# A change to a kernel

A Trainium2 kernel in raw Bass. Each change is traced through the code before it is run; then its result is given, and at the end why.

## The inputs

From the reference program:

~~~python
kernel_name = 'mk_adj_resnorm_d2_adj_r2_2bbd15'
~~~

The reference program's inputs, by name, type and shape:

~~~text
x: float32 [16, 512, 256]
adj: int32 [16, 512, 512]
L0_gnn_attn_w: float32 [3, 512]
L0_gnn_attn_b: float32 [3]
L0_gnn_W1: float32 [3, 256, 1024]
L0_gnn_b1: float32 [3, 1024]
L0_gnn_W2: float32 [3, 1024, 256]
L0_gnn_b2: float32 [3, 256]
L0_gnn_g1: float32 [3, 256]
L0_gnn_beta1: float32 [3, 256]
L0_gnn_g2: float32 [3, 256]
L0_gnn_beta2: float32 [3, 256]
L1_gnn_W_proj: float32 [256, 256]
L1_gnn_W_att: float32 [8, 64]
L1_gnn_b_att: float32 [8]
~~~

## The kernel

This version passes the check below. Parts that the changes do not touch are left out, as marked.

~~~python
from contextlib import ExitStack
import concourse.bass as bass
from concourse import mybir
F32 = mybir.dt.float32
BF16 = mybir.dt.bfloat16
I32 = mybir.dt.int32
ALU = mybir.AluOpType
ACT = mybir.ActivationFunctionType
AX = mybir.AxisListType
RMAX = bass.bass_isa.ReduceOp.max
P = 128
GRAPHS, N, D = 16, 512, 256
LAYERS, FF, HEADS, HD = 3, 1024, 8, 32
T = N // P
DT = D // P
FT = FF // P
PAIRS = GRAPHS // 2
SLOTS = 2 * LAYERS
EPS = 1e-5
# ... lines 20 to 37 stand in the diff
class Counts:
    def __init__(self):
        self.n, self.turn, self.value = {name: START.get(name, 0) for name in GAIN}, None, 0
    def skip(self, name, k=1):
        self.n[name] += k
# ... lines 43 to 45 left out
    def due(self, name, k=1, count=True):
        self.value = self(name, k)
        n = self.n[name]
        if not count:
            self.n[name] -= k
        assert n > 0 or self.turn is None, name
        return n > 0
def pairs(eng, c, body):
    body(0)
    before = dict(c.n)
# ... lines 56 to 69 left out
def heads_of(k, l1):
    if not l1:
        return []
    first = sum(HEADS_IN_SLOT[:k])
    return [((first + i) // HEADS, (first + i) % HEADS) for i in range(HEADS_IN_SLOT[k])]
def build(nc, x, adj, attn_w, attn_b, w1, b1, w2, b2, g1, beta1, g2, beta2, w_proj, w_att, b_att, out,
          scr_n, scr_t):
    ctx = ExitStack()
    with ctx:
        def sb(name, shape, dt=F32):
            return ctx.enter_context(nc.sbuf_tensor(name, shape, dt))
        def pb(name, shape, dt=F32):
            return ctx.enter_context(nc.psum_tensor(name, shape, dt))
        w1_sb = sb("w1_sb", [P, LAYERS, DT, FF])
        w2_sb = sb("w2_sb", [P, LAYERS, FT, D])
# ... lines 85 to 88 left out
        be1_col = cols[:, LAYERS * DT:2 * LAYERS * DT].rearrange("p (l t) -> p l t", l=LAYERS)
# ... lines 90 to 92 left out
        g2_row = sb("g2_row", [P, LAYERS, D])
        be2_row = sb("be2_row", [P, LAYERS, D])
# ... lines 95 to 97 left out
        ident = sb("ident", [P, P])
        ident_b = sb("ident_b", [P, P], BF16)
        mhalf = sb("mhalf", [P, T])
        xin = [sb(f"xin{s}", [P, T, D + 1]) for s in range(2)]
        xs = [sb(f"xs{s}", [P, T, D + 1]) for s in range(2)]
        mask_n = [sb(f"mask_n{s}", [P, T, N], BF16) for s in range(2)]
        mask_t = [sb(f"mask_t{s}", [P, T, N], BF16) for s in range(2)]
        hT = sb("hT", [P, DT, N])
        G = sb("G", [P, FT, N])
        y_att = sb("y_att", [P, T, D])
        y_ffn = sb("y_ffn", [P, T, D])
        x0r = sb("x0r", [P, T, D])
# ... lines 110 to 113 left out
        t1_tmp = sb("t1_tmp", [P, T, N], BF16)
        l1n = sb("l1n", [P, T, N], BF16)
        l1t = sb("l1t", [P, T, N], BF16)
        l1x = [sb(f"l1x{s}", [P, T, D]) for s in range(2)]
        xp = sb("xp", [P, T, HEADS, HD + 1])
        o1 = sb("o1", [P, T, D])
        outb = sb("outb", [P, T, D])
        prob0 = sb("prob0", [P, T, N])
# ... lines 122 to 127 left out
        raw1 = sb("raw1", [P, T, 2 * HEADS])
        s1 = sb("s1", [P, T, HEADS])
        t12 = sb("t12", [P, T, HEADS])
        tneg = sb("tneg", [P, HEADS])
        tall = sb("tall", [P, HEADS])
        tmin = sb("tmin", [P, HEADS])
        mx = sb("mx", [P, T])
# ... lines 135 to 152 stand in the diff
            return ctx.enter_context(nc.semaphore(name))
        s_const, s_wts, s_setup, s_init, s_idn = sem("const"), sem("wts"), sem("setup"), sem("init"), sem("idn")
        s_colT, s_cols = sem("colT"), sem("cols")
        s_xin = [sem("xin0"), sem("xin1")]
        s_x0r, s_adj, s_l1ld = sem("x0r"), sem("adj"), sem("l1ld")
        s_scrn, s_scrt, s_outst = sem("scrn"), sem("scrt"), sem("outst")
        s_mprep, s_mT, s_mTe = sem("mprep"), sem("mT"), sem("mTe")
# ... lines 160 to 166 stand in the diff
        s_tneg, s_tall = sem("tneg"), sem("tall")
        s_x1, s_out = sem("x1"), sem("out")
# ... lines 169 to 176 stand in the diff
            return dram.rearrange("(g s) p n -> g s p n", s=2)[p, s]
        def is_turn(p, n):
            return isinstance(p, int) and p == n
        def state(s, l):
            return xin[s] if l == 0 else xs[s]
        def probs(kind, head):
            return prob0 if kind == 0 else prob1[head % 2]
        def rows(table, l):
            return table[:, l, :].unsqueeze(1).broadcast_to([P, T, D])
        @block.sync
        def _(sp):
            c = Counts()
            def load_x(p, s):
                sp.dma_start(xin[s][:, :, 0:D], nodes(x, p, s)).then_inc(s_xin[s], 16)
            def load_adj(p, s):
                sp.dma_start(adj_sb[:], nodes(adj, p, s)).then_inc(s_adj, 16)
            def bcast(dst, src):
                sp.dma_start(dst, src.partition_broadcast(P)).then_inc(s_const, 16)
            def rows_in(src, at, n):
                column(col_rows[at:at + n, :], src.rearrange("l (t p) -> (l t) p", p=P))
            def column(dst, src):
                sp.dma_start(dst, src).then_inc(s_const, 16)
            def masks(p, s, then_adj=None):
                sp.wait_ge(s_mprep, c("mprep"))
# ... lines 201 to 204 left out
                sp.wait_ge(s_mTe, c("mTe", T))
                sp.sem_inc(s_passed, 1)
                sp.dma_start(flat(scr_t, p, s), t1_tmp[:].rearrange("p t n -> p (t n)")).then_inc(s_scrt, 16)
            def load_x0(p, s):
                sp.wait_ge(s_x1, c("x1"))
                sp.sem_inc(s_passed, 1)
                sp.dma_start(x0r[:], nodes(x, p, s)).then_inc(s_x0r, 16)
            def load_l1(p, s, sent=True):
# ... lines 213 to 217 left out
                sp.wait_ge(s_av1e, c("av1e", HEADS))
# ... lines 219 to 221 left out
            def store_out(p, s):
                sp.wait_ge(s_out, c("out"))
                sp.sem_inc(s_passed, 1)
                sp.dma_start(nodes(out, p, s), outb[:]).then_inc(s_outst, 16)
# ... lines 226 to 241 left out
            for l in range(LAYERS):
                sp.dma_start(w1_sb[:, l], w1[l].rearrange("(t p) f -> p t f", p=P)).then_inc(s_wts, 16)
                sp.dma_start(w2_sb[:, l], w2[l].rearrange("(t p) f -> p t f", p=P)).then_inc(s_wts, 16)
# ... lines 245 to 247 left out
            sp.wait_ge(s_av0e, c("av0e", T))
# ... lines 249 to 252 left out
            def body(p):
                first, last = is_turn(p, 0), is_turn(p, PAIRS - 1)
# ... lines 255 to 257 left out
                if first:
                    sp.dma_start(x0r[:], nodes(x, p, 0)).then_inc(s_x0r, 16)
# ... lines 260 to 262 left out
                sp.wait_ge(s_av0e, c("av0e", T))
# ... lines 264 to 286 left out
        def _(pool):
            c = Counts()
            nc.gpsimd.memset(ident[:], 0.0).then_inc(s_idn, 1)
            nc.gpsimd.memset(ident_b[:], 0.0).then_inc(s_idn, 1)
            nc.gpsimd.memset(mhalf[:], -0.5).then_inc(s_idn, 1)
            pool.wait_ge(s_idn, 3)
            for m in (ident, ident_b):
                nc.gpsimd.affine_select(out=m[:], in_=m[:], compare_op=ALU.not_equal, fill=1.0, base=0,
# ... lines 295 to 303 stand in the diff
                nc.gpsimd.tensor_tensor(h, h, rows(g1_row, l), ALU.mult).then_inc(s_hmul, 1)
                pool.wait_ge(s_hmul, c("hmul"))
                nc.gpsimd.tensor_tensor(h, h, rows(be1_row, l), ALU.add).then_inc(s_hres, 1)
            def least_targets():
                pool.wait_ge(s_tneg, c("tneg"))
# ... lines 309 to 318 stand in the diff
                    (s, l), (s2, l2) = slot_of(k)
                    if not (first and k == 0):
                        finish((k - 1) % SLOTS // 2)
                    residual(s, l)
# ... lines 323 to 336 stand in the diff
            c.skip("max", -2)
            c.skip("av0", -T)
            c.skip("av1", -2)
            c.skip("scrt", -16)
            act.wait_ge(s_colT, 1)
            nc.scalar.copy(cols[:], ffn[0][:, 0:COLS]).then_inc(s_cols, 1)
            act.wait_ge(s_cols, 1)
            def exps(kind, head=None):
                if kind == 0:
                    if c.due("av0", T):
                        act.wait_ge(s_av0, c.value)
                    t, t2 = raw0[:, 1, :], col0[:, 1, :]
                else:
                    if c.due("av1"):
                        act.wait_ge(s_av1, c.value)
                    t, t2 = raw1[:, :, HEADS + head], t12[:, :, head]
                for half in range(2):
                    tiles = range(half * T // 2, (half + 1) * T // 2)
                    if half == 0:
                        act.wait_ge(s_rrow, c("rrow"))
                    for j in tiles:
                        nc.scalar.activation(probs(kind, head)[:, j, :], rrow[0][:], ACT.Exp, bias=t[:, j:j + 1])
                    if half == 0:
                        act.wait_ge(s_rrow, c("rrow"))
                    if c.due("max"):
                        act.wait_ge(s_max, c.value)
# ... lines 363 to 383 stand in the diff
                        act.wait_ge(s_av1, c.value)
                act.wait_ge(s_x1T, c("x1T"))
                nc.scalar.copy(x1T[:, dt, :], av1[:]).then_inc(s_x1Te, 1)
            def values_out(t):
                act.wait_ge(s_proj, c("proj"))
                nc.scalar.copy(xp[:, t, :, 0:HD], av1[:, 0:D].rearrange("p (h k) -> p h k", h=HEADS))
                nc.scalar.copy(raw1[:, t, :], av1[:, D:D + 2 * HEADS]).then_inc(s_xpe, 1)
            def graph_begins():
                for dt in range(DT):
                    state_out(dt)
                for t in range(T):
                    values_out(t)
# ... lines 396 to 421 stand in the diff
                    exps(1, head)
        @block.vector
        def _(dve):
            c = Counts()
# ... lines 426 to 432 stand in the diff
                dve.wait_ge(s_dch, c("dch"))
                dve.sem_inc(s_passed, 1)
                for t in range(T):
# ... lines 436 to 447 stand in the diff
                    dve.wait_ge(s_scrn, c.value)
                v.tensor_scalar(m0[:], adj_sb[:], 0.0, None, ALU.is_gt).then_inc(s_dch, 1)
                dve.wait_ge(s_dch, c("dch"))
                v.tensor_scalar(mask_n[s][:], m0[:], -1.0, BIG, ALU.add, ALU.mult)
                v.tensor_reduce(rmax[:], m0[:], AX.X, ALU.max).then_inc(s_dch, 1)
                dve.wait_ge(s_dch, c("dch"))
                v.tensor_scalar(rmax[:], rmax[:], 0.0, None, ALU.is_le).then_inc(s_dch, 1)
                dve.wait_ge(s_dch, c("dch"))
                for t in range(T):
                    v.tensor_scalar(m1[:, t, :], m0[:, t, :], rmax[:, t:t + 1], None, ALU.max)
                for t in range(T):
                    last = v.scalar_tensor_tensor(dge[:, t, :], adj_sb[:, t, t * P:(t + 1) * P], 0.0, ident_b[:],
                                                  ALU.is_ge, ALU.mult)
                last.then_inc(s_dch, 1)
                dve.wait_ge(s_dch, c("dch"))
                for t in range(T):
                    last = v.tensor_tensor(m0[:, t, t * P:(t + 1) * P], m0[:, t, t * P:(t + 1) * P], dge[:, t, :],
                                           ALU.max)
                last.then_inc(s_mprep, 1)
            def scores(s, l):
                if l == 0:
                    dve.wait_ge(s_xin[s], c(f"xin{s}", 16))
                for a in range(2):
                    for t in range(T):
                        last = v.tensor_tensor_reduce(out=junk2[:, t, a, :], in0=state(s, l)[:, t, 0:D], in1=aw_row[:, l, a, :],
                                                      scale=1.0, scalar=0.0, op0=ALU.mult, op1=ALU.add,
                                                      accum_out=raw0[:, a, t:t + 1])
                last.then_inc(s_st, 1)
                dve.wait_ge(s_st, c("st"))
                v.tensor_scalar(col0[:, 0, :], raw0[:, 0, :], ab_row[:, l:l + 1], None, ALU.add)
                v.tensor_scalar(col0[:, 1, :], raw0[:, 1, :], SLOPE, None, ALU.mult).then_inc(s_dch, 1)
                dve.wait_ge(s_dch, c("dch"))
            def row_maxima(kind, s=None, head=None):
                mask = mask_n[s] if kind == 0 else l1n
                src = col0[:, 0, :] if kind == 0 else s1[:, :, head]
                least = -3.0e38 if kind == 0 else tmin[:, head:head + 1]
                dve.wait_ge(s_trow, c("trow"))
                dve.sem_inc(s_passed, 1)
                for t in range(T):
                    last = v.tensor_tensor_reduce(out=junk[:, t, :], in0=trow[:], in1=mask[:, t, :], scale=1.0,
                                                  scalar=least, op0=ALU.add, op1=ALU.max, accum_out=mx[:, t:t + 1])
                last.then_inc(s_ttr, 1)
                dve.wait_ge(s_ttr, c("ttr"))
                if kind == 0:
                    v.tensor_tensor(mx[:], mx[:], raw0[:, 1, :], ALU.max).then_inc(s_dch, 1)
                    dve.wait_ge(s_dch, c("dch"))
                v.tensor_tensor(z[:], mx[:], src, ALU.add).then_inc(s_dch, 1)
                dve.wait_ge(s_dch, c("dch"))
                v.scalar_tensor_tensor(mrow[:], z[:], SLOPE, z[:], ALU.mult, ALU.max).then_inc(s_dch, 1)
                dve.wait_ge(s_dch, c("dch"))
                v.tensor_tensor(rcol[kind][:, 0, :], src, mrow[:], ALU.subtract)
                v.scalar_tensor_tensor(rcol[kind][:, 1, :], src, SLOPE, mrow[:], ALU.mult,
                                       ALU.subtract).then_inc(s_rcol, 1)
            def combine(kind, s=None, head=None):
                p = probs(kind, head)
                mask = mask_t[s] if kind == 0 else l1t
                for half in range(2):
                    j = slice(half * T // 2, (half + 1) * T // 2)
                    dve.wait_ge(s_exp, c("exp"))
                    v.tensor_tensor(p[:, j, :], p[:, j, :], e2[:, half], ALU.max).then_inc(s_max, 1)
# ... lines 508 to 542 stand in the diff
                                ALU.add).then_inc(s_dch, 1)
                dve.wait_ge(s_dch, c("dch"))
                v.tensor_scalar(t12[:], raw1[:, :, HEADS:], SLOPE, None, ALU.mult)
                v.tensor_reduce(tmin[:], raw1[:, :, HEADS:].rearrange("p t h -> p h t"), AX.X, ALU.min).then_inc(s_dch, 1)
                dve.wait_ge(s_dch, c("dch"))
                v.tensor_scalar(tneg[:], tmin[:], -1.0, None, ALU.mult).then_inc(s_tneg, 1)
                dve.wait_ge(s_tall, c("tall"))
                v.tensor_scalar(tmin[:], tall[:], -1.0, None, ALU.mult).then_inc(s_dch, 1)
                dve.wait_ge(s_dch, c("dch"))
            def head_out(head):
                dve.wait_ge(s_av1, c("av1"))
                v.reciprocal(rec[:], av1_h[:, :, HD]).then_inc(s_dch, 1)
                dve.wait_ge(s_dch, c("dch"))
                v.tensor_tensor(o1[:, :, head * HD:(head + 1) * HD], av1_h[:, :, 0:HD],
                                rec[:].unsqueeze(2).broadcast_to([P, T, HD]), ALU.mult).then_inc(s_av1e, 1)
            def graph_ends(s):
                dve.wait_ge(s_av1e, c("av1e", HEADS))
                v.scalar_tensor_tensor(o1[:], o1[:], 0.0, l1x[s][:], ALU.max, ALU.add).then_inc(s_dch, 1)
# ... lines 561 to 567 stand in the diff
            v.memset(xp[:, :, :, HD:HD + 1], 1.0).then_inc(s_init, 1)
            dve.wait_ge(s_idn, 5)
            make_masks(0)
            dve.wait_ge(s_const, 16 * CONSTS)
            watt = o1[:, 0:2, :].rearrange("p a d -> p (a d)").rearrange("p (h a k) -> p h a k", h=HEADS, a=2)
            prod = y_att[:, 0, :].rearrange("p (h k) -> p h k", h=HEADS)
            for dt in range(DT):
                for a in range(2):
                    v.tensor_tensor(prod, wp_sb[:, dt, 0:D].rearrange("p (h k) -> p h k", h=HEADS),
                                    watt[:, :, a, :], ALU.mult).then_inc(s_dch, 1)
                    dve.wait_ge(s_dch, c("dch"))
                    v.tensor_reduce(wp_sb[:, dt, D + a * HEADS:D + (a + 1) * HEADS], prod, AX.X, ALU.add).then_inc(s_dch, 1)
                    dve.wait_ge(s_dch, c("dch"))
            v.tensor_tensor(be1_row[:], be1_row[:], y_ffn[:, 0:LAYERS, :], ALU.add).then_inc(s_setup, 1)
            scores(0, 0)
            row_maxima(0, 0)
            make_masks(1)
            dve.wait_ge(s_mTe, c("mTe", T))
# ... lines 586 to 592 stand in the diff
                    (s, l), (s2, l2) = slot_of(k)
                    heads = heads_of(k, not first)
                    att = not (last and k == SLOTS - 1)
# ... lines 596 to 611 stand in the diff
                        row_maxima(1, head=heads[0][1])
                    if att:
# ... lines 614 to 648 stand in the diff
                for head in range(HEADS):
                    if head + 1 < HEADS:
                        row_maxima(1, head=head + 1)
                    combine(1, head=head)
                    head_out(head)
                graph_ends(s)
# ... lines 655 to 665 stand in the diff
                for t in range(T):
                    last = te.transpose(row[:, t * P:(t + 1) * P], col[:, t:t + 1].broadcast_to([P, P]), ident[:])
                return last
            def target_row(kind, head=None):
                if kind == 0:
                    pe.wait_ge(s_st, c("st"))
                if c.due("ttr"):
                    pe.wait_ge(s_ttr, c.value)
                spread(trow, raw0[:, 1, :] if kind == 0 else raw1[:, :, HEADS + head]).then_inc(s_trow, 1)
            def exp_rows(kind):
                pe.wait_ge(s_rcol, c("rcol"))
                if c.due("exp", 2):
                    pe.wait_ge(s_exp, c.value)
                for a in range(2):
                    spread(rrow[a], rcol[kind][:, a, :]).then_inc(s_rrow, 1)
# ... lines 681 to 694 stand in the diff
                if head == 0:
                    pe.wait_ge(s_xpe, c("xpe"))
                pe.wait_ge(s_prob, c("prob", 2))
                if c.due("av1e"):
                    pe.wait_ge(s_av1e, c.value)
                for t in range(T):
                    for j in range(T):
# ... lines 702 to 747 stand in the diff
                    pe.wait_ge(s_x1, c("x1"))
                    if c.due("av1e", count=False):
                        pe.wait_ge(s_av1e, c.value)
                else:
                    pe.wait_ge(s_x1Te, c("x1Te"))
                for t in range(T):
                    last = te.transpose(av1[:, t * P:(t + 1) * P], l1x[s][:, t, dt * P:(dt + 1) * P], ident[:])
                last.then_inc(s_x1T, 1)
            def project(t):
                if t == 0:
                    pe.wait_ge(s_x1Te, c("x1Te"))
                else:
                    pe.wait_ge(s_xpe, c("xpe"))
# ... lines 761 to 768 left out
            te.transpose(ffn[0][:, 0:COLS], col_rows[:], ident[0:COLS, 0:COLS]).then_inc(s_colT, 1)
# ... lines 770 to 777 left out
            pe.wait_ge(s_wts, 16 * 2 * LAYERS)
            def body(p):
                first, last = is_turn(p, 0), is_turn(p, PAIRS - 1)
                for k in range(SLOTS):
                    (s, l), (s2, l2) = slot_of(k)
                    heads = heads_of(k, not first)
# ... lines 784 to 834 stand in the diff
            for s in range(2):
                for dt in range(DT):
                    state_in(s, dt)
                for t in range(T):
                    project(t)
                if c.due("xpe", count=False):
                    pe.wait_ge(s_xpe, c.value)
                target_row(1, 0)
                exp_rows(1)
# ... lines 844 to 866 left out
~~~

## The check

Each version is built for the chip and then run in the instruction-level simulator with its race detector on. The run must end, and the outputs must be finite and agree with the reference within bounds. A version can fail by a data race, a semaphore race, a deadlock, NaN or inf, wrong values, a read of memory that it has not written, or a refusal by the build. The simulator fills memory that was never written with NaN and refuses most reads of bytes that still belong to an earlier tile.

## Change 1, to the kernel above

~~~diff
--- before.py
+++ after.py
@@ -20,18 +20,19 @@
 SLOPE = 0.2
 BIG = float(2 ** 100)
 HEADS_IN_SLOT = [3, 3, 2, 3, 3, 2]
-FFN_BANKS = 3
-USES = 2 + FT + T
+BANKS = 2
+PARTS = 2
 UNITS = SLOTS + 2 * HEADS
-DVE_STEPS = SLOTS * (2 + 3 + 1 + 1 + 3 + T) + 2 * HEADS * 3 + 2 * (1 + 2 + 4) + 2 * (3 + 1 + 2)
+DVE_STEPS = SLOTS * (2 + 3 + 1 + 1 + 2 + T) + 2 * HEADS * 3 + 2 * (1 + 2 + 4) + 2 * (3 + 1 + 2)
+ATTENDED, FED, RESIDUAL, LAST = range(4)
 COLS = LAYERS * (2 * DT + FT)
 CONSTS = 13
 GAIN = dict(
     trow=UNITS, ttr=UNITS, rcol=UNITS, rrow=2 * UNITS, exp=2 * UNITS, max=2 * UNITS, prob=2 * UNITS,
     av0=SLOTS * T, av0e=SLOTS * T, hT=SLOTS * DT, hTe=SLOTS * DT, ff1=SLOTS * FT, gelu=SLOTS * FT,
-    ff2=SLOTS * T, ff2e=SLOTS * T, hn=SLOTS, hres=SLOTS, x=SLOTS, st=SLOTS,
+    ff2=SLOTS * PARTS, ff2e=SLOTS * PARTS, hn=SLOTS, hres=SLOTS, x=SLOTS, st=SLOTS,
     av1=2 * HEADS, av1e=2 * HEADS, x1T=2 * DT, x1Te=2 * DT, proj=2 * T, xpe=2 * T,
-    tneg=2, tall=2, mprep=2, mT=2 * T, mTe=2 * T, x1=2, out=2, ve=2 * SLOTS + 4, rstd=2 * SLOTS + 4, hmul=SLOTS,
+    tneg=2, tall=2, mprep=2, mT=2 * T, mTe=2 * T, x1=2, out=2, ve=2 * SLOTS + 4, rstd=2 * SLOTS + 4, shift=SLOTS + 2, hmul=SLOTS,
     xin0=16, xin1=16, x0r=32, adj=32, l1ld=64, scrn=32, scrt=32, outst=32, dch=DVE_STEPS,
 )
 START = dict(av1=2, av1e=1, outst=16)
@@ -135,18 +136,19 @@
         z = sb("z", [P, T])
         mrow = sb("mrow", [P, T])
         rcol = [sb(f"rcol{k}", [P, 2, T]) for k in range(2)]
+        rec0 = sb("rec0", [P, T])
         rec = sb("rec", [P, T])
         rmax = sb("rmax", [P, T])
         stats = sb("stats", [P, T, 6])
         mv = sb("mv", [P, T, 2])
-        veps = sb("veps", [P, T])
-        rstd = sb("rstd", [P, T])
-        ffn = [pb(f"ffn{i}", [P, N]) for i in range(FFN_BANKS)]
+        veps, rstd, nmean, shift = ([sb(f"{name}{i}", [P, T]) for i in range(4)]
+                                    for name in ("veps", "rstd", "nmean", "shift"))
+        ffn = [pb(f"ffn{i}", [P, N]) for i in range(BANKS)]
         trow = pb("trow", [P, N])
         rrow = [pb(f"rrow{i}", [P, N]) for i in range(2)]
-        av0 = pb("av0", [P, N])
+        av0 = [pb(f"av0_{i}", [P, N]) for i in range(BANKS)]
         av1 = pb("av1", [P, N])
-        mT_ps = av0[:, :].bitcast(BF16).rearrange("p (m t i) -> p m t i", m=2, t=T)
+        mT_ps = [b[:, :].bitcast(BF16).rearrange("p (m t i) -> p m t i", m=2, t=T) for b in av0]
         av1_h = av1[:, 0:T * (HD + 1)].rearrange("p (t k) -> p t k", t=T)
         x1T = prob1[0][:, 0:DT, :]
         def sem(name):
@@ -160,7 +162,7 @@
         s_st, s_trow, s_ttr, s_rcol, s_rrow = sem("st"), sem("trow"), sem("ttr"), sem("rcol"), sem("rrow")
         s_exp, s_max, s_prob = sem("exp"), sem("max"), sem("prob")
         s_av0, s_av0e, s_av1, s_av1e = sem("av0"), sem("av0e"), sem("av1"), sem("av1e")
-        s_ve, s_rstd = sem("ve"), sem("rstd")
+        s_ve, s_rstd, s_shift = sem("ve"), sem("rstd"), sem("shift")
         s_hn, s_hT, s_hTe, s_ff1, s_gelu = sem("hn"), sem("hT"), sem("hTe"), sem("ff1"), sem("gelu")
         s_ff2, s_ff2e, s_hmul, s_hres, s_x = sem("ff2"), sem("ff2e"), sem("hmul"), sem("hres"), sem("x")
         s_x1T, s_x1Te, s_proj, s_xpe = sem("x1T"), sem("x1Te"), sem("proj"), sem("xpe")
@@ -169,8 +171,6 @@
         s_dch = sem("dch")
         s_passed = sem("passed")
         block = ctx.enter_context(nc.Block())
-        def ffn_bank(k, use):
-            return ffn[(k * USES + use) % FFN_BANKS]
         def nodes(dram, p, s):
             return dram.rearrange("(g s) (t p) d -> g s p t d", s=2, p=P)[p, s]
         def flat(dram, p, s):
@@ -295,9 +295,14 @@
                                         pattern=[[-1, P]], channel_multiplier=1).then_inc(s_idn, 1)
             pool.wait_ge(s_const, 16 * CONSTS)
             pool.wait_ge(s_setup, 1)
-            def inverse_deviation():
+            def inverse_deviation(which):
                 pool.wait_ge(s_ve, c("ve"))
-                nc.gpsimd.tensor_tensor(rstd[:], veps[:], mhalf[:], ALU.pow).then_inc(s_rstd, 1)
+                nc.gpsimd.tensor_tensor(rstd[which][:], veps[which][:], mhalf[:], ALU.pow).then_inc(s_rstd, 1)
+                if which not in (ATTENDED, RESIDUAL):
+                    c.skip("rstd")
+                else:
+                    pool.wait_ge(s_rstd, c("rstd"))
+                    nc.gpsimd.tensor_tensor(shift[which][:], nmean[which][:], rstd[which][:], ALU.mult).then_inc(s_shift, 1)
             def residual(s, l):
                 h = xs[s][:, :, 0:D]
                 pool.wait_ge(s_hT, c("hT", DT))
@@ -309,10 +314,10 @@
                 pool.sem_inc(s_passed, 1)
                 nc.gpsimd.partition_all_reduce(tall[:], tneg[:], P, RMAX).then_inc(s_tall, 1)
             def finish(l):
-                inverse_deviation()
+                inverse_deviation(FED)
                 if l == LAYERS - 1:
-                    inverse_deviation()
-            inverse_deviation()
+                    inverse_deviation(RESIDUAL)
+            inverse_deviation(ATTENDED)
             def body(p):
                 first, last = is_turn(p, 0), is_turn(p, PAIRS - 1)
                 for k in range(SLOTS):
@@ -323,14 +328,14 @@
                     if k in (0, 3) and not first:
                         least_targets()
                     if not (last and k == SLOTS - 1):
-                        inverse_deviation()
+                        inverse_deviation(ATTENDED)
                     if k in (2, 5) and not first:
-                        inverse_deviation()
+                        inverse_deviation(LAST)
             pairs(pool, c, body)
             finish(LAYERS - 1)
             for s in range(2):
                 least_targets()
-                inverse_deviation()
+                inverse_deviation(LAST)
         @block.scalar
         def _(act):
             c = Counts()
@@ -363,21 +368,27 @@
                     for j in tiles:
                         last = nc.scalar.activation(e2[:, half, j % 2, :], rrow[1][:], ACT.Exp, bias=t2[:, j:j + 1])
                     last.then_inc(s_exp, 1)
-            def transposed(k, dt, l):
+            def transposed(dt, l):
                 act.wait_ge(s_hT, c("hT"))
-                nc.scalar.activation(hT[:, dt, :], ffn_bank(k, dt)[:], ACT.Identity, bias=be1_col[:, l, dt:dt + 1],
+                nc.scalar.activation(hT[:, dt, :], av0[dt][:], ACT.Identity, bias=be1_col[:, l, dt:dt + 1],
                                      scale=g1_col[:, l, dt:dt + 1]).then_inc(s_hTe, 1)
-            def gelu(k, l, f):
+            def gelu(l, f):
                 act.wait_ge(s_ff1, c("ff1"))
-                nc.scalar.activation(G[:, f, :], ffn_bank(k, 2 + f)[:], ACT.Gelu,
+                nc.scalar.activation(G[:, f, :], ffn[f % BANKS][:], ACT.Gelu,
                                      bias=b1_col[:, l, f:f + 1]).then_inc(s_gelu, 1)
             def masks(s):
                 if c.due("scrt", 16):
                     act.wait_ge(s_scrt, c.value)
                 for i in range(T):
                     act.wait_ge(s_mT, c("mT"))
-                    nc.scalar.copy(mask_t[s][:, :, i * P:(i + 1) * P], mT_ps[:, 0])
-                    nc.scalar.copy(t1_tmp[:, :, i * P:(i + 1) * P], mT_ps[:, 1]).then_inc(s_mTe, 1)
+                    nc.scalar.copy(mask_t[s][:, :, i * P:(i + 1) * P], mT_ps[i % BANKS][:, 0])
+                    nc.scalar.copy(t1_tmp[:, :, i * P:(i + 1) * P], mT_ps[i % BANKS][:, 1]).then_inc(s_mTe, 1)
+            def normalise(which, src, dst, done):
+                act.wait_ge(s_shift, c("shift"))
+                for t in range(T):
+                    last = nc.scalar.activation(dst[:, t, 0:D], src[:, t, :], ACT.Identity, bias=shift[which][:, t:t + 1],
+                                                scale=rstd[which][:, t:t + 1])
+                last.then_inc(done, 1)
             def state_out(dt):
                 if dt == 0:
                     if c.due("av1", 2, count=False):
@@ -396,26 +407,37 @@
             masks(0)
             masks(1)
             exps(0)
+            normalise(ATTENDED, y_att, xs[0], s_hn)
             def body(p):
                 first, last = is_turn(p, 0), is_turn(p, PAIRS - 1)
                 for k in range(SLOTS):
                     (s, l), (s2, l2) = slot_of(k)
                     for dt in range(DT):
-                        transposed(k, dt, l)
+                        transposed(dt, l)
                     for f in range(FT):
                         if not first and k in (0, 3):
                             if f < DT:
                                 state_out(f)
                             elif f < DT + T:
                                 values_out(f - DT)
-                        gelu(k, l, f)
-                    if not (last and k == SLOTS - 1):
+                        gelu(l, f)
+                    att = not (last and k == SLOTS - 1)
+                    heads = heads_of(k, not first)
+                    if att:
                         exps(0)
-                    for _, head in heads_of(k, not first):
-                        exps(1, head)
+                    if k == SLOTS - 1 or (k == 0 and not first):
+                        normalise(RESIDUAL, y_ffn, l1x[1 - s], s_x1)
+                    if heads:
+                        exps(1, heads[0][1])
+                        exps(1, heads[1][1])
+                    if att:
+                        normalise(ATTENDED, y_att, xs[s2], s_hn)
+                    if len(heads) > 2:
+                        exps(1, heads[2][1])
                     if not last and k in (4, 5):
                         masks(k - 4)
             pairs(act, c, body)
+            normalise(RESIDUAL, y_ffn, l1x[1], s_x1)
             for s in range(2):
                 graph_begins()
                 for head in range(HEADS):
@@ -426,7 +448,7 @@
             c.skip("scrn", -32)
             c.skip("outst", -16)
             v = nc.vector
-            def norm(src, dst, done):
+            def statistics(which, src):
                 for t in range(T):
                     last = v.bn_stats(stats[:, t, :], src[:, t, 0:D])
                 last.then_inc(s_dch, 1)
@@ -436,12 +458,9 @@
                     last = v.bn_aggr(mv[:, t, :], stats[:, t, :])
                 last.then_inc(s_dch, 1)
                 dve.wait_ge(s_dch, c("dch"))
-                v.tensor_scalar_add(veps[:], mv[:, :, 1], EPS).then_inc(s_ve, 1)
-                dve.wait_ge(s_rstd, c("rstd"))
-                for t in range(T):
-                    last = v.tensor_scalar(dst[:, t, 0:D], src[:, t, 0:D], mv[:, t, 0:1], rstd[:, t:t + 1],
-                                           ALU.subtract, ALU.mult)
-                last.then_inc(done, 1)
+                if which in (ATTENDED, RESIDUAL):
+                    v.tensor_scalar(nmean[which][:], mv[:, :, 0], -1.0, None, ALU.mult)
+                v.tensor_scalar_add(veps[which][:], mv[:, :, 1], EPS).then_inc(s_ve, 1)
             def make_masks(s):
                 dve.wait_ge(s_adj, c("adj", 16))
                 if c.due("scrn", 16):
@@ -508,35 +527,44 @@
                     dve.wait_ge(s_max, c("max"))
                     v.tensor_tensor(p[:, j, :], p[:, j, :], mask[:, j, :], ALU.min).then_inc(s_prob, 1)
             def attended(s, l, t):
+                bank = av0[t % BANKS]
                 dve.wait_ge(s_av0, c("av0"))
-                v.reciprocal(rec[:, 0:1], av0[:, D:D + 1]).then_inc(s_dch, 1)
-                dve.wait_ge(s_dch, c("dch"))
-                v.scalar_tensor_tensor(y_att[:, t, :], av0[:, 0:D], rec[:, 0:1], state(s, l)[:, t, 0:D], ALU.mult,
+                v.reciprocal(rec0[:, t:t + 1], bank[:, D:D + 1]).then_inc(s_dch, 1)
+                dve.wait_ge(s_dch, c("dch"))
+                v.scalar_tensor_tensor(y_att[:, t, :], bank[:, 0:D], rec0[:, t:t + 1], state(s, l)[:, t, 0:D], ALU.mult,
                                        ALU.add).then_inc(s_av0e, 1)
-            def norm_attended(s):
+            def norm_attended():
                 dve.wait_ge(s_av0e, c("av0e", T))
-                norm(y_att, xs[s], s_hn)
-            def fed_forward(k, s, t):
-                if t == 0:
+                statistics(ATTENDED, y_att)
+                c.skip("rstd")
+            def fed_forward(s, part):
+                if part == 0:
                     dve.wait_ge(s_hres, c("hres"))
                 dve.wait_ge(s_ff2, c("ff2"))
-                v.tensor_tensor(y_ffn[:, t, :], ffn_bank(k, 2 + FT + t)[:, 0:D], xs[s][:, t, 0:D],
+                t = slice(part * T // PARTS, (part + 1) * T // PARTS)
+                v.tensor_tensor(y_ffn[:, t, :], ffn[part][:].rearrange("p (t d) -> p t d", d=D), xs[s][:, t, 0:D],
                                 ALU.add).then_inc(s_ff2e, 1)
             def layer_ends(s, l):
-                dve.wait_ge(s_ff2e, c("ff2e", T))
-                norm(y_ffn, y_ffn, s_dch)
-                dve.wait_ge(s_dch, c("dch"))
-                v.tensor_tensor(y_ffn[:], y_ffn[:], rows(g2_row, l), ALU.mult).then_inc(s_dch, 1)
-                dve.wait_ge(s_dch, c("dch"))
-                v.tensor_tensor(xs[s][:, :, 0:D], y_ffn[:], rows(be2_row, l), ALU.add).then_inc(s_x, 1)
+                dve.wait_ge(s_ff2e, c("ff2e", PARTS))
+                statistics(FED, y_ffn)
+                for t in range(T):
+                    last = v.scalar_tensor_tensor(y_ffn[:, t, :], y_ffn[:, t, :], mv[:, t, 0:1], g2_row[:, l, :],
+                                                  ALU.subtract, ALU.mult)
+                last.then_inc(s_dch, 1)
+                dve.wait_ge(s_dch, c("dch"))
+                dve.wait_ge(s_rstd, c("rstd"))
+                for t in range(T):
+                    last = v.scalar_tensor_tensor(xs[s][:, t, 0:D], y_ffn[:, t, :], rstd[FED][:, t:t + 1],
+                                                  be2_row[:, l, :], ALU.mult, ALU.add)
+                last.then_inc(s_x, 1)
                 dve.wait_ge(s_x, c("x"))
-                if l == LAYERS - 1:
-                    dve.wait_ge(s_x0r, c("x0r", 16))
-                    v.tensor_tensor(y_ffn[:], xs[s][:, :, 0:D], x0r[:], ALU.add).then_inc(s_dch, 1)
-                    dve.wait_ge(s_dch, c("dch"))
-                    norm(y_ffn, l1x[s], s_x1)
+            def first_network_ends(s):
+                dve.wait_ge(s_x0r, c("x0r", 16))
+                v.tensor_tensor(y_ffn[:], xs[s][:, :, 0:D], x0r[:], ALU.add).then_inc(s_dch, 1)
+                dve.wait_ge(s_dch, c("dch"))
+                statistics(RESIDUAL, y_ffn)
+                c.skip("rstd")
             def graph_begins():
-                dve.wait_ge(s_x1, c("x1"))
                 dve.wait_ge(s_l1ld, c("l1ld", 32))
                 dve.wait_ge(s_xpe, c("xpe", T))
                 v.tensor_tensor(s1[:], raw1[:, :, 0:HEADS], ba_row[:].unsqueeze(1).broadcast_to([P, T, HEADS]),
@@ -561,7 +589,12 @@
                 dve.wait_ge(s_dch, c("dch"))
                 if c.due("outst", 16):
                     dve.wait_ge(s_outst, c.value)
-                norm(o1, outb, s_out)
+                statistics(LAST, o1)
+                dve.wait_ge(s_rstd, c("rstd"))
+                for t in range(T):
+                    last = v.tensor_scalar(outb[:, t, :], o1[:, t, :], mv[:, t, 0:1], rstd[LAST][:, t:t + 1],
+                                           ALU.subtract, ALU.mult)
+                last.then_inc(s_out, 1)
             dve.sem_inc(s_av1e, START["av1e"])
             for b in xin + xs:
                 v.memset(b[:, :, D:D + 1], 1.0)
@@ -586,7 +619,7 @@
             combine(0, 0)
             for t in range(T):
                 attended(0, 0, t)
-            norm_attended(0)
+            norm_attended()
             def body(p):
                 first, last = is_turn(p, 0), is_turn(p, PAIRS - 1)
                 for k in range(SLOTS):
@@ -596,16 +629,16 @@
                     if not (first and k == 0):
                         layer_ends(1 - s, (k - 1) % SLOTS // 2)
                     late = late_of(k, not first)
+                    if att:
+                        scores(s2, l2)
+                        row_maxima(0, s2)
+                    ends = k == SLOTS - 1 or (k == 0 and not first)
+                    if ends:
+                        first_network_ends(1 - s)
                     if late:
                         head_out(late[0][1])
-                    if att:
-                        scores(s2, l2)
                     if len(late) > 1:
                         combine(1, head=late[1][1])
-                    if att:
-                        row_maxima(0, s2)
-                    if len(late) > 1:
-                        head_out(late[1][1])
                     if heads and k in (0, 3):
                         graph_begins()
                     if heads:
@@ -614,35 +647,38 @@
                         if l2 == 0:
                             dve.wait_ge(s_mTe, c("mTe", T))
                         combine(0, s2)
+                    if len(late) > 1:
+                        head_out(late[1][1])
                     if heads:
                         row_maxima(1, head=heads[1][1])
-                    fed_forward(k, s, 0)
+                    if att:
+                        attended(s2, l2, 0)
+                        attended(s2, l2, 1)
                     if heads:
                         combine(1, head=heads[0][1])
                     if att:
-                        attended(s2, l2, 0)
-                        attended(s2, l2, 1)
-                    fed_forward(k, s, 1)
+                        attended(s2, l2, 2)
+                        attended(s2, l2, 3)
+                        norm_attended()
+                    if ends:
+                        dve.wait_ge(s_x1, c("x1"))
+                    fed_forward(s, 0)
                     if len(heads) > 2:
                         row_maxima(1, head=heads[2][1])
-                    if att:
-                        attended(s2, l2, 2)
-                        attended(s2, l2, 3)
-                        norm_attended(s2)
                     if heads:
                         head_out(heads[0][1])
-                    fed_forward(k, s, 2)
-                    if heads:
                         combine(1, head=heads[1][1])
                     if heads and k % LAYERS == LAYERS - 1:
                         head_out(heads[1][1])
-                    fed_forward(k, s, 3)
+                    fed_forward(s, 1)
                     if heads and k % LAYERS == LAYERS - 1:
                         graph_ends(heads[1][0])
                     if not last and k in (4, 5):
                         make_masks(k - 4)
             pairs(dve, c, body)
             layer_ends(1, LAYERS - 1)
+            first_network_ends(1)
+            dve.wait_ge(s_x1, c("x1"))
             for s in range(2):
                 graph_begins()
                 row_maxima(1, head=0)
@@ -655,11 +691,11 @@
         @block.tensor
         def _(pe):
             c = Counts()
-            c.skip("ff2e", -3)
+            c.skip("ff2e", -BANKS)
             c.skip("ttr", -1)
             c.skip("exp", -2)
-            c.skip("av0e", -1)
-            c.skip("mTe", -1)
+            c.skip("av0e", -BANKS)
+            c.skip("mTe", -BANKS)
             c.skip("av1e", -1)
             te = nc.tensor
             def spread(row, col):
@@ -681,14 +717,14 @@
             def attend(s, l, t):
                 if t == 0:
                     pe.wait_ge(s_prob, c("prob", 2))
-                    if c.due("mTe", count=False):
+                    if c.due("mTe", BANKS, count=False):
                         pe.wait_ge(s_mTe, c.value)
                     if l == 0:
                         pe.wait_ge(s_xin[s], c(f"xin{s}", 16))
                 if c.due("av0e"):
                     pe.wait_ge(s_av0e, c.value)
                 for j in range(T):
-                    last = te.matmul(av0[:, 0:D + 1], prob0[:, j, t * P:(t + 1) * P], state(s, l)[:, j, :],
+                    last = te.matmul(av0[t % BANKS][:, 0:D + 1], prob0[:, j, t * P:(t + 1) * P], state(s, l)[:, j, :],
                                      start=j == 0, stop=j == T - 1)
                 last.then_inc(s_av0, 1)
             def attend_head(head):
@@ -702,46 +738,46 @@
                         last = te.matmul(av1_h[:, t, :], prob1[head % 2][:, j, t * P:(t + 1) * P], xp[:, j, head, :],
                                          start=j == 0, stop=j == T - 1)
                 last.then_inc(s_av1, 1)
-            def transpose_state(k, s, dt):
+            def transpose_state(s, dt):
                 if dt == 0:
+                    if c.due("mTe", BANKS, count=False):
+                        pe.wait_ge(s_mTe, c.value)
                     pe.wait_ge(s_hn, c("hn"))
-                if c.due("ff2e"):
-                    pe.wait_ge(s_ff2e, c.value)
-                for t in range(T):
-                    last = te.transpose(ffn_bank(k, dt)[:, t * P:(t + 1) * P], xs[s][:, t, dt * P:(dt + 1) * P], ident[:])
+                for t in range(T):
+                    last = te.transpose(av0[dt][:, t * P:(t + 1) * P], xs[s][:, t, dt * P:(dt + 1) * P], ident[:])
                 last.then_inc(s_hT, 1)
-            def first_product(k, l, f):
+            def first_product(l, f):
                 if f == 0:
+                    pe.wait_ge(s_hTe, c("hTe", DT))
+                if f < BANKS:
                     if c.due("ff2e"):
                         pe.wait_ge(s_ff2e, c.value)
-                    pe.wait_ge(s_hTe, c("hTe", DT))
-                if f >= FFN_BANKS:
+                else:
                     pe.wait_ge(s_gelu, c("gelu"))
                 for dt in range(DT):
-                    last = te.matmul(ffn_bank(k, 2 + f)[:], w1_sb[:, l, dt, f * P:(f + 1) * P], hT[:, dt, :],
+                    last = te.matmul(ffn[f % BANKS][:], w1_sb[:, l, dt, f * P:(f + 1) * P], hT[:, dt, :],
                                      start=dt == 0, stop=dt == DT - 1)
                 last.then_inc(s_ff1, 1)
-            def second_product(k, l, t):
+            def second_product(l, t):
                 if t == 0:
-                    pe.wait_ge(s_gelu, c("gelu", FFN_BANKS))
-                if t == FFN_BANKS:
-                    if c.due("ff2e"):
-                        pe.wait_ge(s_ff2e, c.value)
+                    pe.wait_ge(s_gelu, c("gelu", BANKS))
+                part, at = t // (T // PARTS), t % (T // PARTS) * D
                 for f in range(FT):
-                    last = te.matmul(ffn_bank(k, 2 + FT + t)[:, 0:D], G[:, f, t * P:(t + 1) * P], w2_sb[:, l, f, :],
+                    last = te.matmul(ffn[part][:, at:at + D], G[:, f, t * P:(t + 1) * P], w2_sb[:, l, f, :],
                                      start=f == 0, stop=f == FT - 1)
-                last.then_inc(s_ff2, 1)
+                if at + D == T // PARTS * D:
+                    last.then_inc(s_ff2, 1)
             def masks(first):
                 pe.wait_ge(s_mprep, c("mprep"))
                 for i in range(T):
                     if i == 0:
-                        if c.due("av0e", count=False):
+                        if c.due("av0e", BANKS, count=False):
                             pe.wait_ge(s_av0e, c.value)
                     if c.due("mTe"):
                         pe.wait_ge(s_mTe, c.value)
                     for m, src in enumerate((m0, m1)):
                         for j in range(T):
-                            last = te.transpose(mT_ps[:, m, j, :], src[:, i, j * P:(j + 1) * P], ident_b[:])
+                            last = te.transpose(mT_ps[i % BANKS][:, m, j, :], src[:, i, j * P:(j + 1) * P], ident_b[:])
                     last.then_inc(s_mT, 1)
             def state_in(s, dt):
                 if dt == 0:
@@ -784,51 +820,53 @@
                     late = late_of(k, not first)
                     att = not (last and k == SLOTS - 1)
                     for dt in range(DT):
-                        transpose_state(k, s, dt)
+                        transpose_state(s, dt)
                     for f in range(FT):
                         if not first and k in (0, 3):
                             if f < DT:
                                 state_in(k // 3, f)
                             elif f < DT + T:
                                 project(f - DT)
-                        if f == 2 and late:
-                            attend_head(late[0][1])
                         if f == 5 and att:
                             target_row(0)
-                        if f == 6:
-                            if len(late) > 1:
-                                attend_head(late[1][1])
-                            if att:
-                                exp_rows(0)
-                            if heads:
-                                if k in (0, 3):
-                                    if c.due("xpe", count=False):
-                                        pe.wait_ge(s_xpe, c.value)
-                                target_row(1, heads[0][1])
-                        first_product(k, l, f)
-                    second_product(k, l, 0)
+                        first_product(l, f)
+                    if att:
+                        exp_rows(0)
+                    if heads and k in (0, 3):
+                        if c.due("xpe", count=False):
+                            pe.wait_ge(s_xpe, c.value)
+                    if heads:
+                        target_row(1, heads[0][1])
+                    if late:
+                        attend_head(late[0][1])
+                    if not late:
+                        second_product(l, 0)
+                    if len(late) > 1:
+                        attend_head(late[1][1])
                     if heads:
                         exp_rows(1)
                         target_row(1, heads[1][1])
+                    if late:
+                        second_product(l, 0)
                     if att:
                         attend(s2, l2, 0)
                         attend(s2, l2, 1)
-                    second_product(k, l, 1)
                     if heads:
                         exp_rows(1)
                     if len(heads) > 2:
                         target_row(1, heads[2][1])
+                    second_product(l, 1)
                     if att:
                         attend(s2, l2, 2)
                         attend(s2, l2, 3)
                     if heads:
                         attend_head(heads[0][1])
-                    second_product(k, l, 2)
+                    second_product(l, 2)
                     if len(heads) > 2:
                         exp_rows(1)
                     if heads and k % LAYERS == LAYERS - 1:
                         attend_head(heads[1][1])
-                    second_product(k, l, 3)
+                    second_product(l, 3)
                     if not last and k in (4, 5):
                         masks(False)
             pairs(pe, c, body)
~~~

### Trace

**Step 1. Inventory, in diff order.**
- Constants: `FFN_BANKS`/`USES` give way to `BANKS = 2`, `PARTS = 2`. `DVE_STEPS` loses 1 per slot, `ff2`/`ff2e` become `SLOTS * PARTS`, and `shift` is new.
- Buffers: `rec0` is new. `veps, rstd, nmean, shift` have four copies each, `ffn` has 2 banks, `av0` is two banks and `mT_ps` two views.
- Semaphore `s_shift` is new; `ffn_bank` goes.
- Pool: `inverse_deviation(which)` also makes `shift` for ATTENDED and RESIDUAL.
- ACT: `transposed` reads `av0[dt]`, `gelu` reads `ffn[f % BANKS]`, masks alternate banks, and `normalise` writes `xs` or `l1x`.
- DVE: `statistics` replaces `norm`. `attended`, `fed_forward`, `layer_ends`, `first_network_ends`, `graph_begins`, `graph_ends` and the slot order change.
- PE: skips, bank indices, two `second_product` tiles per bank, and slot order change.

**Step 2. Are the counts right?**
Per slot, `dch` gets scores 1, row maxima 3, attended T, statistics 2, and layer end 2+1. That is 9+T, and 2+3+1+1+2+T agrees. Per graph it gets 3 (first network end), 3 (graph begins), 3 (graph ends) and 4 (masks), so 26 for two; 14+12 agrees. `rstd` is 6 FED + 6 ATTENDED + 2 RESIDUAL + 2 LAST = 16 = 2*6+4. `shift` is 6+2 = 8. The constants match the code.

**Step 3. Does the order of `ve`, `rstd` and `shift` agree between engines?**
Pool order is FED, RESIDUAL at k=5 and at k=0 of later turns, ATTENDED, then LAST at k=2,5. `finish((k-1) % SLOTS // 2)` gives l=2 exactly at k=5 and k=0. DVE runs `layer_ends`, `first_network_ends` under `ends`, `norm_attended`, `graph_ends`, which is the same order. DVE skips `rstd` once for each ATTENDED and RESIDUAL, so its FED and LAST waits name the right value. ACT consumes `shift` RESIDUAL before ATTENDED, as Pool makes them. In the last turn at k=5 there is no ATTENDED on any of the three engines. After the loop Pool and DVE do FED then RESIDUAL, and ACT does RESIDUAL and writes `l1x[1]`.

**Step 4. PSUM bank total and reuse of `ffn`.**
2 ffn + trow + 2 rrow + 2 av0 + av1 = 8 banks. It fits exactly.
PE starts `ff2e` at -2. At k=0, f=0 and 1 give -1 and 0, so no wait. At k=1, f=0 waits for 1 (part 0 read) and f=1 waits for 2. f=2 waits for gelu 1 and f=7 for gelu 6; `second_product(l, 0)` takes two more, making 8. So bank 0 is free when t=0 writes it.
Tiles t=0,1 go to columns 0:256 and 256:512 of one bank. Does the second `start` spoil the first? The Trainium skill's PSUM page says a first matmul clears bits over the bank, not data. The first group has already ended (f=7) before t=1 starts, so its sums stay. The increment comes at t=1 and t=3, and `fed_forward` reads `[P,2,256]` after it. No second PSUM operand is in that instruction.

**Step 5. Reuse of `av0`.**
`transpose_state` writes `av0[0]`, `av0[1]` after `s_hn`. That increment follows shift, ve, and all four `av0e`, so DVE reads are over. Masks left from slot 4 or 5 are covered by `c.due("mTe", BANKS, count=False)`: with n = 4M-2 it waits for 4M. ACT reads of the transposes are covered before `attend` by `pe.wait_ge(s_hTe, c("hTe", DT))` at f=0. `attend` waits: initially -1, 0, 1, 2 for t=0..3, so t=2 waits for attended 0. In a later slot t=0 has 4A-1, which is attended 2, the last reader of bank 0. Masks wait for all av0e, and i=2 waits for mTe 1. Bank sharing is ordered.

**Step 6. New cross-engine buffers: can ACT or DVE overwrite something live?**
- `y_att`: ACT reads it in `normalise(ATTENDED)`, and DVE writes it in the next slot's `attended`, before any `hres` wait. The order comes from `row_maxima(0, s2)`: its `trow` is made by PE at f=5, after PE's `pe.wait_ge(s_hn, c("hn"))`. Closed.
- `y_ffn`: ACT reads it for RESIDUAL; DVE rewrites it in `fed_forward(s, 0)`, preceded by `dve.wait_ge(s_x1, c("x1"))`.
- `l1x[0]` at k=5: the last reader, `graph_ends(0)` at k=2, precedes the `ve` that leads to `shift`. `l1x[1]` at k=0 follows `graph_ends(1)` at k=5 likewise.
- `xs[s2]`: readers for l2=0 are `first_network_ends(s2)`, at k=5 for xs[0] and k=0 for xs[1], both earlier on DVE in the same slot.
- `shift/rstd/nmean/veps[ATTENDED]`: Pool rewrites after `hT`, which follows `hn`; DVE writes after the `trow` chain. The RESIDUAL copies follow DVE's x1 wait.
- `mv`: read by `layer_ends` before the next `bn_aggr`, with dch waits between.
- `rcol[1]`: each rewrite follows a `trow` issued after the earlier `exp_rows(1)`.

**Step 7. Deadlock, middle slot k=1 of a middle turn (late a,b; heads h0,h1,h2).**
PE passes target_row(0) at f=5, once scores are done. DVE does row maxima 0. PE `exp_rows(0)` needs exp of b, from the previous slot's last `exps`; that needs max of a, combined at that slot's end. PE target h0, attend a; DVE head_out a, combine b; PE attend b. ACT `exps(0)` needs max of b, now given. DVE row maxima h0, PE exp_rows h0 (needs exp of unit 0), target h1, product 0, attend 0,1 after combine 0. DVE head_out b, row maxima h1, attended 0,1, combine h0. ACT `exps(h1)` needs PE's exp_rows h1 and max of h0; both arrive before DVE asks for attended 2. PE target h2, products, attend 2,3. DVE `norm_attended`, then ACT normalises. ACT `exps(h2)` needs av1 of h0, issued before exp_rows h2. DVE row maxima h2, head_out h0, combine h1, `fed_forward(s, 1)`. No cycle appears.

**Step 8. Ends and edges.**
k=5: `first_network_ends` needs only rstd FED. Pool makes the RESIDUAL shift before `residual`. ACT normalises after `exps(0)`, whose max comes from combine b, which DVE reaches without x1. x1 is asked for later. In k=2,5 PE attends h1 before product 3 and DVE does head_out h1 before part 1; they agree. PE's `state_in` takes x1 of k=5 at k=0 and x1 of k=0 at k=3. With `first`, heads and late are empty and no stale wait is left. `probs` order on PE (a, b, 0, h0) equals DVE's combines.

**Step 9. Values and legality.**
`(y - mean) * g2`, then `* rstd + be2`, equals the old layer norm. `rstd*y + (-mean*rstd)` equals the old normalisation. ACT takes `[P,1]` scale and bias as before. Pool touches SBUF only, and waits for `rstd` before it multiplies. New SBUF is 15 tiles of 16 bytes net; the total cannot be formed. Lines 110-113 and 122-127 are left out, so any aliasing of `junk` or `junk2` under the moved `scores` and `row_maxima` cannot be checked.

**Step 10. Weighing.**
No fault was found. The riskiest new access is DVE's rewrite of `y_att` against ACT's read, closed by `pe.wait_ge(s_hn, c("hn"))` ahead of `target_row(0)`. Hidden aliases and SBUF room remain as small risks. The forecast is that the version passes.

Verdict before the run: it passes the check (chance of passing: 83 in 100).

### Result

The version passed the check.

## Why change 1 passed

A near version failed with a data race:

~~~text
RaceCondition: Single-core race (core 0)
WRITE(rec) without proper synchronization with prior op READ(rec) which is DVE instruction #83, but this WRITE is only synchronized with DVE instructions through #82.
Prior Instruction I-2574 : DVE TensorScalarPtr wait:S[dch]>=21 out=[dt.float32@y_att_set:[[1024, 128], [1, 256]]] in=[dt.float32@av0_0_set:[[512, 128], [1, 256]], dt.float32@rec_set:[[4, 128], [1, 1]], dt.float32@xin0_set:[[1028, 128], [1, 256]]] op0=AluOpType.mult reverse0=False op1=AluOpType.add reverse1=False apply_transpose=False is_tensor_scalar_addr=False is_scalar_tensor_tensor=True is_tensor_tensor_scan=False negate_second_output=False  update:S[av0e]++1
[cut]
~~~

From that version to this one:

~~~diff
--- before.py
+++ after.py
@@ -137,4 +137,5 @@
         mrow = sb("mrow", [P, T])
         rcol = [sb(f"rcol{k}", [P, 2, T]) for k in range(2)]
+        rec0 = sb("rec0", [P, T])
         rec = sb("rec", [P, T])
         rmax = sb("rmax", [P, T])
@@ -529,7 +530,7 @@
                 bank = av0[t % BANKS]
                 dve.wait_ge(s_av0, c("av0"))
-                v.reciprocal(rec[:, 0:1], bank[:, D:D + 1]).then_inc(s_dch, 1)
-                dve.wait_ge(s_dch, c("dch"))
-                v.scalar_tensor_tensor(y_att[:, t, :], bank[:, 0:D], rec[:, 0:1], state(s, l)[:, t, 0:D], ALU.mult,
+                v.reciprocal(rec0[:, t:t + 1], bank[:, D:D + 1]).then_inc(s_dch, 1)
+                dve.wait_ge(s_dch, c("dch"))
+                v.scalar_tensor_tensor(y_att[:, t, :], bank[:, 0:D], rec0[:, t:t + 1], state(s, l)[:, t, 0:D], ALU.mult,
                                        ALU.add).then_inc(s_av0e, 1)
             def norm_attended():
~~~

The easiest place to break is the reciprocal scratch in `attended`. With one `av0` bank, PE skipped `av0e` by -1, so `attend` for t=1 waited for `av0e` 1. DVE's wait on `s_av0` for t=1 therefore also proved that the first tile's `scalar_tensor_tensor` had read `rec`. With `c.skip("av0e", -BANKS)`, t=1 reaches 0 and does not wait, so `s_av0` can come while that read is still open.

The near version kept `rec[:, 0:1]` for every tile. Its message gives a WRITE of `rec` after a READ by DVE instruction #83, synchronized only through #82. The printed prior instruction reads `rec` and `av0_0` and increments `av0e`. The other half is likely the next tile's `v.reciprocal(rec[:, 0:1], ...)`.

Here `rec0[:, t:t + 1]` gives the four tiles separate columns. A column is rewritten only in the next slot's `attended`, after `dve.wait_ge(s_av0e, c("av0e", T))` in `norm_attended`. The write-to-read step inside a tile is held by the `s_dch` wait.

The deciding rule comes from the message: queue order on DVE does not order a write behind an earlier read of the same bytes; a semaphore wait or an explicit drain must. The original kernel shared `rec` safely through the one-bank chain.

On a chip. No chip run of this version is shown, and a pass in the simulator leaves that open.

The trace in hindsight. The forecast was right. Steps 4 to 7 carried it, by recounting the bank waits and the order of the engines. The deciding spot was missed: step 1 only lists `rec0` as new, and no later step asks why it exists. Step 5 worked out the `av0e` values -1, 0, 1, 2, which show that t=1 no longer waits, but tested only the PSUM banks and not the DVE scratch. Step 8 is wrong that `first_network_ends` needs only rstd FED: it also waits for the `x0r` load through `dve.wait_ge(s_x0r, c("x0r", 16))`, though the pass shows no deadlock there. Steps 6, 7 and 8 relied on `slot_of` or `late_of`, whose bodies are left out. The pass settles the doubts about SBUF room and about aliases of `junk` and `junk2` for the simulator.

To carry over. When a PSUM tile goes from one bank to two and the producer's wait is loosened, check each scratch buffer of the consumer that the old one-bank wait also protected, even between two instructions of one engine.
